# Layer norm, linear attention and sign-weight feed-forward gating the attention output

A Trainium2 kernel in raw Bass for eight cores, and a series of changes to it. Each change is traced through the code, then its result is given.

Each core normalises all 4096 rows of one batch in 32 steps, projects keys and values, and sums over all rows their products into `ps_kv` and the keys into `ps_ks`. Its own 2048 rows then go in two chunks of 1024 through 16 query heads, the output projection, 64 up units and 64 down units with sign weights. A gate then adds to `x` the attention output times a silu of the feed-forward result. Query, up and down weights pass through the six slots of `wring`; in chunk 0 the scalar engine makes the signs and sync stores them to `sgnS`, and chunk 1 loads them back. Five 32 KiB blocks of `big` are reused by successive phases, and the five engine programs are ordered only by explicit semaphore counts.

## The inputs

The reference program's inputs, by name, type and shape, before any split over the cores:

~~~text
L0_attn_hidden_states: float32 [4, 4096, 2048]
L0_attn_Wq: float32 [2048, 2048]
L0_attn_bq: float32 [2048]
L0_attn_Wk: float32 [512, 2048]
L0_attn_bk: float32 [512]
L0_attn_Wv: float32 [512, 2048]
L0_attn_bv: float32 [512]
L0_attn_Wo: float32 [2048, 2048]
L0_ffn_up_weight: float32 [8192, 2048]
L0_ffn_down_weight: float32 [2048, 8192]
L0_ffn_up_scale: float32 [8192]
L0_ffn_down_scale: float32 [2048]
L0_ffn_output_scale: float32 [1]
~~~

## The kernel

This version passes the check below.

~~~python
import numpy as np
from contextlib import ExitStack
import concourse.bass as bass
import concourse.mybir as mybir
from concourse.bass_utils import run_bass_kernel_spmd
F32 = mybir.dt.float32
BF16 = mybir.dt.bfloat16
AF = mybir.ActivationFunctionType
ALU = mybir.AluOpType
B, S, DM, H, KVH, DH = 4, 4096, 2048, 16, 4, 8192
KD = KVH * 128
DC = DM // 128
HC = DH // 128
G = H // KVH
T = S // 2
CT = 1024
NCH = T // CT
NSUB = S // 128
NOWN = T // 128
NG = DM // 512
TB = CT // 512
TT = CT // 128
NW = 6
NR = 4
UNITS = H + HC + HC
U0 = H
D0 = H + HC
NP = DM // 512
JQ = HC // 4
KB32 = 32768
def is_signed(u):
    return U0 <= u < UNITS
def is_query(u):
    return u % UNITS < U0
def query_loads(u):
    return sum(1 for v in range(u % NW, u + 1, NW) if is_query(v))
def sign_loads(u):
    return sum(1 for v in range(u % NW, u + 1, NW) if not is_query(v) and not is_signed(v))
def sign_stores(u):
    return sum(1 for v in range(u % NW, u + 1, NW) if is_signed(v))
def build():
    nc = bass.Bass("TRN2", target_bir_lowering=False)
    def ext(name, shape, kind="ExternalInput", dt=F32):
        return nc.dram_tensor(name, shape, dt, kind=kind)
    x_own = ext("x_own", [T, DM])
    x_oth = ext("x_oth", [T, DM])
    wq_pre = ext("wq_pre", [H, 128, DM])
    wo_pre = ext("wo_pre", [NP, 128, H * 512])
    up_pre = ext("up_pre", [HC, 128, DM])
    dn_pre = ext("dn_pre", [HC, 128, DM])
    wk_cm = ext("wk_cm", [128, DC * KD])
    wv_cm = ext("wv_cm", [128, DC * KD])
    bq_d = ext("bq_t", [128, H])
    bk_d = ext("bk_r", [1, KD])
    bv_d = ext("bv_r", [1, KD])
    us_d = ext("us_t", [128, HC])
    ds_d = ext("ds_r", [1, DM])
    os_d = ext("os_r", [1, 1])
    y_d = ext("y", [T, DM], "ExternalOutput")
    sgnS = ext("sgnS", [2 * HC, 128, DM], "Internal", BF16)
    xnS = ext("xnS", [128, DC * CT], "Internal", BF16)
    sS = ext("sS", [T // 128, NP, 128, 512], "Internal", BF16)
    with ExitStack() as top:
        def sem(name):
            return top.enter_context(nc.semaphore(name))
        def sb(name, shape, dt):
            return top.enter_context(nc.sbuf_tensor(name, shape, dt))
        ident = sb("ident", [128, 128], BF16)
        kvb = sb("kvb", [128, KD], BF16)
        ksbc = sb("ksbc", [128, KVH * 128], BF16)
        ksf = sb("ksf", [128, KVH], F32)
        ones_b = sb("ones_b", [128, 128], BF16)
        ceps5 = sb("ceps5", [128, 1], F32)
        ceps6 = sb("ceps6", [128, 1], F32)
        bq_t = sb("bq_tb", [128, H], F32)
        usc = sb("uscb", [128, HC], F32)
        os_bc = sb("os_bc", [128, 1], F32)
        bn24 = [sb(f"bn24_{i}", [128, 6 * NG], F32) for i in range(4)]
        mv = [sb(f"mv{i}", [128, 2], F32) for i in range(4)]
        lnv = [sb(f"lnv{i}", [128, 1], F32) for i in range(4)]
        rstd = [sb(f"rstd{i}", [128, 1], F32) for i in range(4)]
        negmr = [sb(f"negmr{i}", [128, 1], F32) for i in range(4)]
        wring = [sb(f"wring{i}", [128, DM], BF16) for i in range(NW)]
        raw_slab = sb("raw_slab", [128, NR * DM], BF16)
        big = sb("big", [128, 5 * KB32 // 2], BF16)
        def part(slab, byte0, nbytes, dt):
            piece = slab[:, byte0 // 2:(byte0 + nbytes) // 2]
            return piece if dt == BF16 else piece.bitcast(dt)
        def blk(k, byte0, nbytes, dt):
            return part(big, k * KB32 + byte0, nbytes, dt)
        raw = [part(raw_slab, i * 4096, 4096, BF16) for i in range(NR)]
        kb = [part(raw_slab, i * 2048, 2048, F32) for i in range(2)]
        ke = [part(raw_slab, 4096 + i * 2048, 2048, F32) for i in range(2)]
        sk_t = [part(raw_slab, 8192 + i * 1024, 1024, BF16) for i in range(2)]
        v_t = [part(raw_slab, 10240 + i * 1024, 1024, BF16) for i in range(2)]
        bk_bc = part(raw_slab, 12288, 2048, F32)
        bv_bc = part(raw_slab, 14336, 2048, F32)
        x_t = [blk(0, i * 8192, 8192, F32) for i in range(4)]
        xn_tm = [blk(1, i * 4096, 4096, BF16) for i in range(4)]
        xo = [blk(1, 16384 + i * 4096, 4096, BF16) for i in range(4)]
        wkb = blk(2, 0, 16384, BF16)
        wvb = blk(2, 16384, 16384, BF16)
        xn_first = blk(4, 0, KB32, BF16)
        xn_second_tmp = blk(3, 0, KB32, BF16)
        xn_second = blk(0, 0, KB32, BF16)
        xnT = [xn_first, xn_second]
        attn_t = blk(2, 0, KB32, BF16)
        wo_sl = [blk(3, i * 16384, 16384, BF16) for i in range(2)]
        e_q = [blk(1, i * 2048, 2048, F32) for i in range(4)]
        r_q = [blk(1, 8192 + i * 2048, 2048, F32) for i in range(4)]
        sq_t = [blk(1, 16384 + i * 1024, 1024, BF16) for i in range(4)]
        lnn = [blk(1, 20480 + i * 2048, 2048, F32) for i in range(2)]
        rec = [blk(1, 24576 + i * 2048, 2048, F32) for i in range(2)]
        s_st = [blk(1, 28672 + i * 1024, 1024, BF16) for i in range(4)]
        HBLK = [[0, 1, 2, 3], [4, 1, 2, 3]]
        def hid(c, j):
            return blk(HBLK[c][j // 16], (j % 16) * 2048, 2048, BF16)
        EBLK = [4, 0]
        dsb = [[blk(EBLK[c], i * 2048, 2048, F32) for i in range(2)] for c in range(2)]
        tb = [[blk(EBLK[c], 4096 + i * 2048, 2048, F32) for i in range(8)] for c in range(2)]
        s_ld = [[blk(EBLK[c], 20480 + i * 1024, 1024, BF16) for i in range(4)] for c in range(2)]
        x_ld = [[blk(EBLK[c], 24576 + i * 2048, 2048, F32) for i in range(4)] for c in range(2)]
        s_ld2 = [part(raw_slab, i * 1024, 1024, BF16) for i in range(4)]
        x_ld2 = [part(raw_slab, 4096 + i * 2048, 2048, F32) for i in range(4)]
        def gate_bufs(c, half):
            if c == 1 and half == 1:
                return s_ld2, x_ld2
            return s_ld[c], x_ld[c]
        with ExitStack() as pa:
            ps_tr = [pa.enter_context(nc.psum_tensor(f"ps_tr{i}", [128, DM], BF16))
                     for i in range(2)]
            ps_k = pa.enter_context(nc.psum_tensor("ps_k", [128, 512], F32))
            ps_v = pa.enter_context(nc.psum_tensor("ps_v", [128, 512], F32))
            ps_kv = pa.enter_context(nc.psum_tensor("ps_kv", [128, KD], F32))
            ps_ks = pa.enter_context(nc.psum_tensor("ps_ks", [128, KVH], F32))
        PS = [top.enter_context(nc.psum_tensor(f"psc{i}", [128, 512], F32)) for i in range(8)]
        RING = [PS[0:4], PS[4:8]]
        AUX = [PS[4:8], PS[0:4]]
        smalls_in = sem("smalls_in")
        ident_s = sem("ident_s")
        ones_s = sem("ones_s")
        wk_in = [sem(f"wk_in{i}") for i in range(4)]
        wv_in = [sem(f"wv_in{i}") for i in range(4)]
        x_in = [sem(f"x_in{i}") for i in range(4)]
        stats = sem("stats")
        aggr = sem("aggr")
        lnv_s = sem("lnv_s")
        rstd_s = sem("rstd_s")
        negmr_s = sem("negmr_s")
        xn_s = sem("xn_s")
        tr_s = sem("tr_s")
        fm_s = sem("fm_s")
        kps_s = sem("kps_s")
        vps_s = sem("vps_s")
        kb_s = sem("kb_s")
        kneg_s = sem("kneg_s")
        ke_s = sem("ke_s")
        sk_s = sem("sk_s")
        vt_s = sem("vt_s")
        kv_s = sem("kv_s")
        ksf_s = sem("ksf_s")
        kvb_s = sem("kvb_s")
        xn_out = sem("xn_out")
        xn_back = sem("xn_back")
        w_in = [sem(f"w_in{i}") for i in range(NW)]
        sg_in = [sem(f"sg_in{i}") for i in range(NW)]
        w_out = [sem(f"w_out{i}") for i in range(NW)]
        raw_in = [sem(f"raw_in{i}") for i in range(NR)]
        sgn_s = sem("sgn_s")
        unit_s = sem("unit_s")
        eq_s = sem("eq_s")
        rq_s = sem("rq_s")
        sq_s = sem("sq_s")
        nps_s = sem("nps_s")
        pm_s = sem("pm_s")
        lnn_s = sem("lnn_s")
        rec_s = sem("rec_s")
        attn_s = sem("attn_s")
        wo_in = [sem(f"wo_in{i}") for i in range(2)]
        wops_s = sem("wops_s")
        wev_s = sem("wev_s")
        s_out = [sem(f"s_out{i}") for i in range(4)]
        relu_s = sem("relu_s")
        dna_s = sem("dna_s")
        dsb_in = [sem(f"dsb_in{i}") for i in range(2)]
        s_in = [sem(f"s_in{i}") for i in range(4)]
        xr_in = [sem(f"xr_in{i}") for i in range(4)]
        tmul_s = sem("tmul_s")
        silu_s = sem("silu_s")
        gs_s = sem("gs_s")
        yadd_s = sem("yadd_s")
        y_out = [sem(f"y_out{i}") for i in range(8)]
        def xn_dst(st):
            if st < TT:
                return xn_first.rearrange("p (d t) -> p d t", d=DC)[:, :, st * 128:(st + 1) * 128]
            if st < NOWN:
                k = st - TT
                return xn_second_tmp.rearrange(
                    "p (d t) -> p d t", d=DC)[:, :, k * 128:(k + 1) * 128]
            return xo[st % 4].rearrange("p (d t) -> p d t", d=DC)
        def slot_free(e, u):
            if u >= NW:
                e.wait_ge(unit_s, u - NW + 1)
                if is_signed(u - NW):
                    e.wait_ge(w_out[u % NW], 16 * sign_stores(u - NW))
        def tensor_program(e):
            def transposes(st):
                e.wait_ge(xn_s, st + 1)
                if st == 0:
                    e.wait_ge(ident_s, 2)
                if st >= 2:
                    e.wait_ge(fm_s, st - 1)
                for dc in range(DC):
                    mm = e.transpose(ps_tr[st % 2][:, dc * 128:(dc + 1) * 128],
                                     xn_tm[st % 4][:, dc * 128:(dc + 1) * 128], ident[:])
                mm.then_inc(tr_s, 1)
            def kv_sum(st):
                p = st % 2
                e.wait_ge(sk_s, st + 1)
                e.wait_ge(vt_s, st + 1)
                if st == 0:
                    e.wait_ge(ones_s, 3)
                for kh in range(KVH):
                    first = st == 0 and kh == 0
                    final = st == NSUB - 1 and kh == KVH - 1
                    cols = slice(kh * 128, (kh + 1) * 128)
                    e.matmul(ps_kv[:, cols], sk_t[p][:, cols], v_t[p][:, cols],
                             start=first, stop=final, skip_group_check=True)
                    mm = e.matmul(ps_ks[:, kh:kh + 1], sk_t[p][:, cols], ones_b[:, 0:1],
                                  start=first, stop=final, skip_group_check=True)
                mm.then_inc(kv_s, 1)
            transposes(0)
            for st in range(NSUB):
                if st + 1 < NSUB:
                    transposes(st + 1)
                xd = xn_dst(st)
                e.wait_ge(fm_s, st + 1)
                if st >= 1:
                    e.wait_ge(kb_s, st)
                for dc in range(DC):
                    if st == 0 and dc % 4 == 0:
                        e.wait_ge(wk_in[dc // 4], 16)
                    mm = e.matmul(ps_k[:, :], xd[:, dc, :], wkb[:, dc * KD:(dc + 1) * KD],
                                  start=(dc == 0), stop=(dc == DC - 1))
                mm.then_inc(kps_s, 1)
                if st >= 1:
                    e.wait_ge(vt_s, st)
                for dc in range(DC):
                    if st == 0 and dc % 4 == 0:
                        e.wait_ge(wv_in[dc // 4], 16)
                    mm = e.matmul(ps_v[:, :], xd[:, dc, :], wvb[:, dc * KD:(dc + 1) * KD],
                                  start=(dc == 0), stop=(dc == DC - 1))
                mm.then_inc(vps_s, 1)
                if st >= 1:
                    kv_sum(st - 1)
            def weights_ready(c, u):
                g = c * UNITS + u
                if is_signed(g):
                    e.wait_ge(sgn_s, u - U0 + 1)
                elif is_query(g):
                    e.wait_ge(w_in[g % NW], 16 * query_loads(g))
                else:
                    e.wait_ge(sg_in[g % NW], 16 * sign_loads(g))
            def ring_unit(c, u):
                g = c * UNITS + u
                weights_ready(c, u)
                if u == 0 and c == 1:
                    e.wait_ge(xn_back, 16)
                if u < 2:
                    if c == 0:
                        e.wait_ge(fm_s, NSUB)
                    else:
                        e.wait_ge(tmul_s, 28)
                elif u - 2 < H:
                    e.wait_ge(rq_s, 2 * (c * H + u - 1))
                    e.wait_ge(eq_s, 2 * (c * H + u - 1))
                else:
                    e.wait_ge(relu_s, 2 * (c * HC + u - 1 - U0))
                for dc in range(DC):
                    for b in range(TB):
                        mm = e.matmul(RING[c][(u % 2) * 2 + b][:, :],
                                      wring[g % NW][:, dc * 128:(dc + 1) * 128],
                                      xnT[c][:, dc * CT + b * 512:dc * CT + (b + 1) * 512],
                                      start=(dc == 0), stop=(dc == DC - 1))
                mm.then_inc(unit_s, 1)
            def attn_tail(c, f):
                n = c * H + f
                kh = f // G
                cols = slice(kh * 128, (kh + 1) * 128)
                if f == 0 and c == 0:
                    e.wait_ge(kvb_s, 5)
                    e.wait_ge(kb_s, NSUB)
                    e.wait_ge(vt_s, NSUB)
                elif f == 0:
                    e.wait_ge(tmul_s, 32)
                for b in range(TB):
                    e.wait_ge(sq_s, 2 * n + b + 1)
                    if f >= 1:
                        e.wait_ge(lnn_s, 2 * (n - 1) + b + 1)
                    e.matmul(AUX[c][2 + b][:, :], ksbc[:, cols], sq_t[(f % 2) * 2 + b],
                             start=True, stop=True).then_inc(nps_s, 1)
                for b in range(TB):
                    if f >= 1:
                        e.wait_ge(attn_s, 2 * (n - 1) + b + 1)
                    e.matmul(AUX[c][b][:, :], kvb[:, cols], sq_t[(f % 2) * 2 + b],
                             start=True, stop=True).then_inc(pm_s, 1)
            def down_half(c, q, half):
                g = c * UNITS + D0 + q
                p, jq = q // JQ, q % JQ
                banks = AUX[c] if half == 0 else RING[c]
                if half == 0:
                    weights_ready(c, D0 + q)
                if p == 0:
                    e.wait_ge(relu_s, 2 * (c * HC + 4 * jq + 4))
                if jq == 0:
                    if p >= 1:
                        e.wait_ge(tmul_s, c * 32 + (p - 1) * 8 + half * 4 + 4)
                    elif half == 0:
                        e.wait_ge(wev_s, 32 * (c + 1))
                    else:
                        e.wait_ge(relu_s, 2 * HC * (c + 1))
                for jj in range(4):
                    j = jq * 4 + jj
                    h = hid(c, j)
                    for t in range(4):
                        col = (half * 4 + t) * 128
                        mm = e.matmul(banks[t][:, :], h[:, col:col + 128],
                                      wring[g % NW][:, jj * 512:(jj + 1) * 512],
                                      start=(j == 0), stop=(j == HC - 1))
                if half == 1:
                    mm.then_inc(unit_s, 1)
                elif jq == JQ - 1:
                    mm.then_inc(dna_s, 1)
            for c in range(NCH):
                for f in range(H):
                    ring_unit(c, f)
                    if c == 0 and f == 0:
                        kv_sum(NSUB - 1)
                    if f >= 1:
                        attn_tail(c, f - 1)
                ring_unit(c, U0)
                attn_tail(c, H - 1)
                ring_unit(c, U0 + 1)
                for nb in range(NP):
                    e.wait_ge(wo_in[nb % 2], 16 * (c * 2 + nb // 2 + 1))
                    for t in range(TT):
                        m = nb * TT + t
                        if m == 0:
                            e.wait_ge(attn_s, 2 * H * (c + 1))
                            e.wait_ge(lnn_s, 2 * H * (c + 1))
                        elif m >= 4:
                            e.wait_ge(wev_s, c * 32 + m - 3)
                        for h in range(H):
                            mm = e.matmul(AUX[c][m % 4][:, :],
                                          attn_t[:, h * CT + t * 128:h * CT + (t + 1) * 128],
                                          wo_sl[nb % 2][:, h * 512:(h + 1) * 512],
                                          start=(h == 0), stop=(h == H - 1))
                        mm.then_inc(wops_s, 1)
                for u in range(U0 + 2, D0):
                    ring_unit(c, u)
                for q in range(HC):
                    down_half(c, q, 0)
                    if q >= 1:
                        down_half(c, q - 1, 1)
                down_half(c, HC - 1, 1)
        def vector_program(e):
            def ln_stats(st):
                sl = st % 4
                e.wait_ge(x_in[sl], 16 * (st // 4 + 1))
                if st >= 4:
                    e.wait_ge(negmr_s, st - 3)
                    e.wait_ge(lnv_s, st - 3)
                for g in range(NG):
                    e.bn_stats(bn24[sl][:, g * 6:(g + 1) * 6],
                               x_t[sl][:, g * 512:(g + 1) * 512]).then_inc(stats, 1)
                e.wait_ge(stats, NG * (st + 1))
                e.bn_aggr(mv[sl][:], bn24[sl][:]).then_inc(aggr, 1)
            def ln_shift(st):
                sl = st % 4
                e.wait_ge(rstd_s, st + 1)
                if st >= 4:
                    e.wait_ge(xn_s, st - 3)
                e.scalar_tensor_tensor(negmr[sl][:], mv[sl][:, 0:1], -1.0, rstd[sl][:],
                                       ALU.mult, ALU.mult).then_inc(negmr_s, 1)
            def to_features(st):
                e.wait_ge(tr_s, st + 1)
                if st >= NOWN + 4:
                    e.wait_ge(vps_s, st - 3)
                e.tensor_copy(xn_dst(st), ps_tr[st % 2][:, :].rearrange(
                    "p (d t) -> p d t", d=DC)).then_inc(fm_s, 1)
            e.memset(ones_b[:], 1.0).then_inc(ones_s, 1)
            e.memset(ceps5[:], 1e-5).then_inc(ones_s, 1)
            e.memset(ceps6[:], 1e-6).then_inc(ones_s, 1)
            for st in range(3):
                ln_stats(st)
                ln_shift(st)
            to_features(0)
            for st in range(NSUB):
                p = st % 2
                if st + 1 < NSUB:
                    to_features(st + 1)
                if st + 3 < NSUB:
                    ln_stats(st + 3)
                e.wait_ge(kps_s, st + 1)
                if st == 0:
                    e.wait_ge(smalls_in, 16 * 5)
                if st >= 2:
                    e.wait_ge(sk_s, st - 1)
                e.tensor_tensor(kb[p], ps_k[:, :], bk_bc, ALU.add).then_inc(kb_s, 1)
                e.wait_ge(kb_s, st + 1)
                e.tensor_scalar_min(ke[p], kb[p], 0.0).then_inc(kneg_s, 1)
                if st + 3 < NSUB:
                    ln_shift(st + 3)
                e.wait_ge(ke_s, st + 1)
                if st >= 2:
                    e.wait_ge(kv_s, st - 1)
                e.scalar_tensor_tensor(sk_t[p], kb[p], 0.0, ke[p],
                                       ALU.max, ALU.add).then_inc(sk_s, 1)
                e.wait_ge(vps_s, st + 1)
                e.tensor_tensor(v_t[p], ps_v[:, :], bv_bc, ALU.add).then_inc(vt_s, 1)
            def q_act(c, f):
                n = c * H + f
                e.wait_ge(unit_s, c * UNITS + f + 1)
                for b in range(TB):
                    i = (f % 2) * 2 + b
                    if f >= 2:
                        e.wait_ge(sq_s, 2 * (n - 2) + b + 1)
                    if b == 1:
                        e.wait_ge(eq_s, 2 * n + 1)
                    e.tensor_scalar(r_q[i], RING[c][i][:, :], bq_t[:, f:f + 1], 0.0,
                                    ALU.add, ALU.max).then_inc(rq_s, 1)
                for b in range(TB):
                    i = (f % 2) * 2 + b
                    e.wait_ge(eq_s, 2 * n + 2 - b)
                    e.wait_ge(rq_s, 2 * n + b + 1)
                    if f >= 2:
                        e.wait_ge(pm_s, 2 * (n - 2) + b + 1)
                    e.scalar_tensor_tensor(sq_t[i], e_q[i], 1.0, r_q[i],
                                           ALU.min, ALU.add).then_inc(sq_s, 1)
            def attn_scale(c, f):
                n = c * H + f
                for b in range(TB):
                    e.wait_ge(rec_s, 2 * n + b + 1)
                    e.wait_ge(pm_s, 2 * n + b + 1)
                    e.tensor_tensor(attn_t[:, f * CT + b * 512:f * CT + (b + 1) * 512],
                                    AUX[c][b][:, :], rec[b], ALU.mult).then_inc(attn_s, 1)
            def relu(c, u):
                j = u - U0
                e.wait_ge(unit_s, c * UNITS + u + 1)
                if c == 1 and j == 0:
                    for k in range(8):
                        e.wait_ge(y_out[k], 16 * NP)
                if j == 16:
                    for k in range(4):
                        e.wait_ge(s_out[k], 16 * 8 * (c + 1))
                for b in range(TB):
                    e.tensor_scalar(hid(c, j)[:, b * 512:(b + 1) * 512],
                                    RING[c][(u % 2) * 2 + b][:, :], usc[:, j:j + 1], 0.0,
                                    ALU.mult, ALU.max).then_inc(relu_s, 1)
            def gate(c, p, half):
                grp = (c * NP + p) * 2 + half
                banks = AUX[c] if half == 0 else RING[c]
                if half == 0:
                    e.wait_ge(dna_s, c * NP + p + 1)
                    e.wait_ge(dsb_in[p % 2], 16 * (c * 2 + p // 2 + 1))
                else:
                    e.wait_ge(unit_s, c * UNITS + D0 + (p + 1) * JQ)
                for t in range(4):
                    k = half * 4 + t
                    if c * NP + p >= 1:
                        e.wait_ge(y_out[k], 16 * (c * NP + p))
                    e.tensor_tensor(tb[c][k], banks[t][:, :], dsb[c][p % 2],
                                    ALU.mult).then_inc(tmul_s, 1)
                for t in range(4):
                    k = half * 4 + t
                    e.wait_ge(silu_s, grp * 4 + t + 1)
                    e.wait_ge(s_in[t], 16 * (grp + 1))
                    e.tensor_tensor(tb[c][k], tb[c][k], gate_bufs(c, half)[0][t],
                                    ALU.mult).then_inc(gs_s, 1)
                for t in range(4):
                    k = half * 4 + t
                    e.wait_ge(gs_s, grp * 4 + t + 1)
                    e.wait_ge(xr_in[t], 16 * (grp + 1))
                    e.tensor_tensor(tb[c][k], tb[c][k], gate_bufs(c, half)[1][t],
                                    ALU.add).then_inc(yadd_s, 1)
            for c in range(NCH):
                for f in range(H):
                    q_act(c, f)
                    if c == 0 and f == 0:
                        e.wait_ge(kv_s, NSUB)
                        e.tensor_copy(kvb[:], ps_kv[:, :]).then_inc(kvb_s, 1)
                        e.tensor_copy(ksf[:], ps_ks[:, :]).then_inc(ksf_s, 1)
                        e.wait_ge(ksf_s, 1)
                        for kh in range(KVH):
                            e.tensor_scalar(ksbc[:, kh * 128:(kh + 1) * 128], ones_b[:],
                                            ksf[:, kh:kh + 1], None,
                                            ALU.mult).then_inc(kvb_s, 1)
                    if f >= 1:
                        attn_scale(c, f - 1)
                relu(c, U0)
                attn_scale(c, H - 1)
                for u in range(U0 + 1, D0):
                    relu(c, u)
                for p in range(NP):
                    gate(c, p, 0)
                    gate(c, p, 1)
        def scalar_program(e):
            def ln_rstd(st):
                sl = st % 4
                e.wait_ge(aggr, st + 1)
                if st >= 4:
                    e.wait_ge(negmr_s, st - 3)
                e.activation(lnv[sl][:], mv[sl][:, 1:2], AF.Ln, bias=ceps5[:]).then_inc(lnv_s, 1)
                e.wait_ge(lnv_s, st + 1)
                e.activation(rstd[sl][:], lnv[sl][:], AF.Exp, scale=-0.5).then_inc(rstd_s, 1)
            def ln_apply(st):
                sl = st % 4
                e.wait_ge(negmr_s, st + 1)
                if st >= 4:
                    e.wait_ge(tr_s, st - 3)
                e.activation(xn_tm[sl], x_t[sl], AF.Identity,
                             scale=rstd[sl][:], bias=negmr[sl][:]).then_inc(xn_s, 1)
            e.dma_start(bq_t[:], bq_d[:, :]).then_inc(smalls_in, 16)
            e.dma_start(usc[:], us_d[:, :]).then_inc(smalls_in, 16)
            e.dma_start(os_bc[:], os_d[0:1, :].broadcast_to([128, 1])).then_inc(smalls_in, 16)
            e.dma_start(bk_bc, bk_d[0:1, :].broadcast_to([128, KD])).then_inc(smalls_in, 16)
            e.dma_start(bv_bc, bv_d[0:1, :].broadcast_to([128, KD])).then_inc(smalls_in, 16)
            e.wait_ge(ones_s, 3)
            for st in range(3):
                ln_rstd(st)
                ln_apply(st)
            for st in range(NSUB):
                if st + 3 < NSUB:
                    ln_rstd(st + 3)
                e.wait_ge(kneg_s, st + 1)
                e.activation(ke[st % 2], ke[st % 2], AF.Exp).then_inc(ke_s, 1)
                if st + 3 < NSUB:
                    ln_apply(st + 3)
            def q_exp(c, f):
                n = c * H + f
                e.wait_ge(unit_s, c * UNITS + f + 1)
                if c == 0 and f == 0:
                    e.wait_ge(smalls_in, 16 * 5)
                for b in (1, 0):
                    i = (f % 2) * 2 + b
                    if f >= 2:
                        e.wait_ge(sq_s, 2 * (n - 2) + b + 1)
                    if b == 0:
                        e.wait_ge(rq_s, 2 * n + 1)
                    e.activation(e_q[i], RING[c][i][:, :], AF.Exp,
                                 bias=bq_t[:, f:f + 1]).then_inc(eq_s, 1)
            def recip(c, f):
                n = c * H + f
                for b in range(TB):
                    e.wait_ge(nps_s, 2 * n + b + 1)
                    if n >= 1:
                        e.wait_ge(rec_s, 2 * (n - 1) + b + 1)
                    e.activation(lnn[b], AUX[c][2 + b][:, :], AF.Ln,
                                 bias=ceps6[:]).then_inc(lnn_s, 1)
                for b in range(TB):
                    e.wait_ge(lnn_s, 2 * n + b + 1)
                    if n >= 1:
                        e.wait_ge(attn_s, 2 * (n - 1) + b + 1)
                    e.activation(rec[b], lnn[b], AF.Exp, scale=-1.0).then_inc(rec_s, 1)
            def sign(u):
                r = u - U0
                e.wait_ge(raw_in[r % NR], 16 * (r // NR + 1))
                slot_free(e, u)
                e.sign(wring[u % NW][:], raw[r % NR]).then_inc(sgn_s, 1)
            def silu(c, p, half):
                grp = (c * NP + p) * 2 + half
                for t in range(4):
                    k = half * 4 + t
                    e.wait_ge(tmul_s, grp * 4 + t + 1)
                    e.activation(tb[c][k], tb[c][k], AF.Silu, scale=os_bc[:]).then_inc(silu_s, 1)
            for c in range(NCH):
                for f in range(H):
                    q_exp(c, f)
                    if f >= 1:
                        recip(c, f - 1)
                    if c == 0 and f + NW >= U0:
                        sign(f + NW)
                recip(c, H - 1)
                if c == 0:
                    sign(U0 + NW)
                    sign(U0 + 1 + NW)
                for m in range(NP * TT):
                    i = c * 32 + m
                    e.wait_ge(wops_s, i + 1)
                    if i >= 4:
                        e.wait_ge(s_out[m % 4], 16 * (i // 4))
                    e.copy(s_st[m % 4], AUX[c][m % 4][:, :]).then_inc(wev_s, 1)
                if c == 0:
                    for u in range(U0 + 2 + NW, D0 + NW):
                        sign(u)
                for q in range(HC):
                    if q % JQ == JQ - 2:
                        silu(c, q // JQ, 0)
                    if c == 0 and q + NW < HC:
                        sign(D0 + q + NW)
                    if q % JQ == JQ - 1:
                        silu(c, q // JQ, 1)
        def gpsimd_program(e):
            def w_load(c, f):
                g = c * UNITS + f
                slot_free(e, g)
                e.dma_start(wring[g % NW][:], wq_pre[f, :, :]).then_inc(w_in[g % NW], 16)
            def wo_load(c, nb):
                if nb >= 2:
                    e.wait_ge(wops_s, c * 32 + (nb - 1) * TT)
                elif c == 0:
                    e.wait_ge(xn_out, 16)
                    e.wait_ge(vps_s, NOWN)
                else:
                    e.wait_ge(unit_s, UNITS)
                e.dma_start(wo_sl[nb % 2], wo_pre[nb, :, :]).then_inc(wo_in[nb % 2], 16)
            def raw_load(r):
                if r >= NR:
                    e.wait_ge(sgn_s, r - NR + 1)
                else:
                    e.wait_ge(kv_s, NSUB)
                src = up_pre[r, :, :] if r < HC else dn_pre[r - HC, :, :]
                e.dma_start(raw[r % NR], src).then_inc(raw_in[r % NR], 16)
            for i in range(4):
                cols = slice(i * 4 * KD, (i + 1) * 4 * KD)
                e.dma_start(wkb[:, cols], wk_cm[:, cols]).then_inc(wk_in[i], 16)
            e.memset(ident[:], 0.0).then_inc(ident_s, 1)
            e.wait_ge(ident_s, 1)
            e.affine_select(out=ident[:], in_=ident[:], compare_op=ALU.not_equal,
                            fill=1.0, base=0, pattern=[[-1, 128]],
                            channel_multiplier=1).then_inc(ident_s, 1)
            for i in range(4):
                cols = slice(i * 4 * KD, (i + 1) * 4 * KD)
                e.dma_start(wvb[:, cols], wv_cm[:, cols]).then_inc(wv_in[i], 16)
            e.wait_ge(fm_s, 8)
            for f in range(NW):
                w_load(0, f)
            wo_load(0, 0)
            wo_load(0, 1)
            for r in range(NR):
                raw_load(r)
            for f in range(NW, H):
                w_load(0, f)
            for r in range(NR, NR + 8):
                raw_load(r)
            wo_load(0, 2)
            wo_load(0, 3)
            for r in range(NR + 8, 2 * HC):
                raw_load(r)
            for f in range(NW + 2):
                w_load(1, f)
            wo_load(1, 0)
            for f in range(NW + 2, NW + 6):
                w_load(1, f)
            wo_load(1, 1)
            for f in range(NW + 6, H):
                w_load(1, f)
            wo_load(1, 2)
            wo_load(1, 3)
        def sync_program(e):
            def x_load(st):
                sl = st % 4
                src = x_own if st < NOWN else x_oth
                r0 = (st % NOWN) * 128
                if st >= 4:
                    e.wait_ge(xn_s, st - 3)
                    e.wait_ge(aggr, st - 3)
                e.dma_start(x_t[sl], src[r0:r0 + 128, :]).then_inc(x_in[sl], 16)
            def sign_store(u):
                e.wait_ge(sgn_s, u - U0 + 1)
                e.dma_start(sgnS[u - U0, :, :], wring[u % NW][:]).then_inc(w_out[u % NW], 16)
            def sign_load(u):
                g = UNITS + u
                slot_free(e, g)
                e.wait_ge(w_out[u % NW], 16 * sign_stores(u))
                e.dma_start(wring[g % NW][:], sgnS[u - U0, :, :]).then_inc(sg_in[g % NW], 16)
            def unit_step(c, u):
                if c == 0:
                    sign_store(u)
                else:
                    sign_load(u)
            def s_store(c, m):
                nb, t = m // TT, m % TT
                e.wait_ge(wev_s, c * 32 + m + 1)
                e.dma_start(sS[c * TT + t, nb, :, :], s_st[m % 4]).then_inc(s_out[m % 4], 16)
            def rows(c, half, t):
                r0 = c * CT + (half * 4 + t) * 128
                return slice(r0, r0 + 128)
            def gate_loads(c, p, half):
                grp = (c * NP + p) * 2 + half
                cols = slice(p * 512, (p + 1) * 512)
                if p == 0 and half == 0:
                    e.wait_ge(unit_s, c * UNITS + D0)
                    for k in range(4):
                        e.wait_ge(s_out[k], 16 * 8 * (c + 1))
                if half == 0:
                    if c * NP + p >= 2:
                        e.wait_ge(tmul_s, (c * NP + p - 1) * 8)
                    e.dma_start(dsb[c][p % 2],
                                ds_d[0:1, cols].broadcast_to([128, 512])).then_inc(
                                    dsb_in[p % 2], 16)
                sl, xl = gate_bufs(c, half)
                before = grp if c == 0 or grp == 8 else grp - 1
                if before >= 1:
                    e.wait_ge(yadd_s, before * 4)
                for t in range(4):
                    e.dma_start(sl[t], sS[c * TT + half * 4 + t, p, :, :]).then_inc(
                        s_in[t], 16)
                    e.dma_start(xl[t], x_own[rows(c, half, t), cols]).then_inc(
                        xr_in[t], 16)
            def y_stores(c, p, half):
                grp = (c * NP + p) * 2 + half
                cols = slice(p * 512, (p + 1) * 512)
                for t in range(4):
                    k = half * 4 + t
                    e.wait_ge(yadd_s, grp * 4 + t + 1)
                    e.dma_start(y_d[rows(c, half, t), cols], tb[c][k]).then_inc(y_out[k], 16)
            x_load(0)
            e.wait_ge(wk_in[1], 16)
            x_load(1)
            e.wait_ge(wk_in[3], 16)
            x_load(2)
            e.wait_ge(wv_in[1], 16)
            x_load(3)
            e.wait_ge(wv_in[3], 16)
            for st in range(NSUB):
                if st == NOWN:
                    e.wait_ge(fm_s, NOWN)
                    e.dma_start(xnS[:, :], xn_second_tmp).then_inc(xn_out, 16)
                if st + 4 < NSUB:
                    x_load(st + 4)
            for c in range(NCH):
                for u in range(U0, U0 + 8):
                    unit_step(c, u)
                for m in range(NP * TT):
                    s_store(c, m)
                for u in range(U0 + 8, D0):
                    unit_step(c, u)
                for q in range(HC):
                    p, jq = q // JQ, q % JQ
                    unit_step(c, D0 + q)
                    if jq == 6 and p >= 1:
                        y_stores(c, p - 1, 0)
                        if c == 0:
                            gate_loads(c, p - 1, 1)
                    if jq == 9 and p >= 1:
                        y_stores(c, p - 1, 1)
                    if jq == 12:
                        gate_loads(c, p, 0)
                        if c == 1:
                            gate_loads(c, p, 1)
                    if c == 0 and q == HC - 4:
                        e.wait_ge(unit_s, D0 + 3 * JQ + 4)
                        e.dma_start(xn_second, xnS[:, :]).then_inc(xn_back, 16)
                y_stores(c, NP - 1, 0)
                if c == 0:
                    gate_loads(c, NP - 1, 1)
                y_stores(c, NP - 1, 1)
            for k in range(8):
                e.wait_ge(y_out[k], 16 * NP * NCH)
        with nc.Block() as block:
            block.tensor(tensor_program)
            block.vector(vector_program)
            block.scalar(scalar_program)
            block.gpsimd(gpsimd_program)
            block.sync(sync_program)
    return nc
def _host_layout(inputs):
    x = np.asarray(inputs["L0_attn_hidden_states"])
    Wq = np.asarray(inputs["L0_attn_Wq"])
    Wo = np.asarray(inputs["L0_attn_Wo"])
    up = np.asarray(inputs["L0_ffn_up_weight"])
    dn = np.asarray(inputs["L0_ffn_down_weight"])
    shared = dict(
        wq_pre=np.ascontiguousarray(
            Wq.reshape(H, 128, DC, 128).transpose(0, 3, 2, 1).reshape(H, 128, DM)),
        wo_pre=np.ascontiguousarray(
            Wo.reshape(NP, 512, H, 128).transpose(0, 3, 2, 1).reshape(NP, 128, H * 512)),
        up_pre=np.ascontiguousarray(
            up.reshape(HC, 128, DC, 128).transpose(0, 3, 2, 1).reshape(HC, 128, DM)),
        dn_pre=np.ascontiguousarray(
            dn.T.reshape(JQ, 4, 128, NP, 512).transpose(3, 0, 2, 1, 4).reshape(HC, 128, DM)),
        wk_cm=np.ascontiguousarray(
            np.asarray(inputs["L0_attn_Wk"]).T.reshape(DC, 128, KD)
            .transpose(1, 0, 2).reshape(128, DC * KD)),
        wv_cm=np.ascontiguousarray(
            np.asarray(inputs["L0_attn_Wv"]).T.reshape(DC, 128, KD)
            .transpose(1, 0, 2).reshape(128, DC * KD)),
        bq_t=np.ascontiguousarray(np.asarray(inputs["L0_attn_bq"]).reshape(H, 128).T),
        bk_r=np.ascontiguousarray(np.asarray(inputs["L0_attn_bk"]).reshape(1, KD)),
        bv_r=np.ascontiguousarray(np.asarray(inputs["L0_attn_bv"]).reshape(1, KD)),
        us_t=np.ascontiguousarray(
            np.asarray(inputs["L0_ffn_up_scale"]).reshape(HC, 128).T),
        ds_r=np.ascontiguousarray(
            np.asarray(inputs["L0_ffn_down_scale"]).reshape(1, DM)),
        os_r=np.ascontiguousarray(
            np.asarray(inputs["L0_ffn_output_scale"]).reshape(1, 1)),
    )
    in_maps = []
    for c in range(2 * B):
        b, h = c // 2, c % 2
        m = dict(shared)
        m["x_own"] = np.ascontiguousarray(x[b, h * T:(h + 1) * T])
        m["x_oth"] = np.ascontiguousarray(x[b, (1 - h) * T:(2 - h) * T])
        in_maps.append(m)
    return in_maps
def kernel(**inputs):
    in_maps = _host_layout(inputs)
    nc = build()
    res = run_bass_kernel_spmd(nc, in_maps, core_ids=list(range(2 * B)))
    y = np.empty((B, S, DM), dtype=np.float32)
    for c in range(2 * B):
        b, h = c // 2, c % 2
        y[b, h * T:(h + 1) * T] = res.results[c]["y"]
    return y
~~~

## The check

Each version is built for the chip and then run in the instruction-level simulator with its race detector on. The run must end, and the outputs must be finite and agree with the reference within bounds. A version can fail by a data race (a PSUM bank conflict among them), a semaphore race, a deadlock, NaN or inf, wrong values, a read of memory that it has not written, or a refusal by the build. The simulator fills memory that was never written with NaN and refuses most reads of bytes that still belong to an earlier tile.

## Change 1, to the kernel above

~~~diff
--- before.py
+++ after.py
@@ -120,12 +120,6 @@
         tb = [[blk(EBLK[c], 4096 + i * 2048, 2048, F32) for i in range(8)] for c in range(2)]
         s_ld = [[blk(EBLK[c], 20480 + i * 1024, 1024, BF16) for i in range(4)] for c in range(2)]
         x_ld = [[blk(EBLK[c], 24576 + i * 2048, 2048, F32) for i in range(4)] for c in range(2)]
-        s_ld2 = [part(raw_slab, i * 1024, 1024, BF16) for i in range(4)]
-        x_ld2 = [part(raw_slab, 4096 + i * 2048, 2048, F32) for i in range(4)]
-        def gate_bufs(c, half):
-            if c == 1 and half == 1:
-                return s_ld2, x_ld2
-            return s_ld[c], x_ld[c]
         with ExitStack() as pa:
             ps_tr = [pa.enter_context(nc.psum_tensor(f"ps_tr{i}", [128, DM], BF16))
                      for i in range(2)]
@@ -475,13 +469,13 @@
                     k = half * 4 + t
                     e.wait_ge(silu_s, grp * 4 + t + 1)
                     e.wait_ge(s_in[t], 16 * (grp + 1))
-                    e.tensor_tensor(tb[c][k], tb[c][k], gate_bufs(c, half)[0][t],
+                    e.tensor_tensor(tb[c][k], tb[c][k], s_ld[c][t],
                                     ALU.mult).then_inc(gs_s, 1)
                 for t in range(4):
                     k = half * 4 + t
                     e.wait_ge(gs_s, grp * 4 + t + 1)
                     e.wait_ge(xr_in[t], 16 * (grp + 1))
-                    e.tensor_tensor(tb[c][k], tb[c][k], gate_bufs(c, half)[1][t],
+                    e.tensor_tensor(tb[c][k], tb[c][k], x_ld[c][t],
                                     ALU.add).then_inc(yadd_s, 1)
             for c in range(NCH):
                 for f in range(H):
@@ -647,13 +641,13 @@
             wo_load(0, 3)
             for r in range(NR + 8, 2 * HC):
                 raw_load(r)
-            for f in range(NW + 2):
+            for f in range(NW + 4):
                 w_load(1, f)
             wo_load(1, 0)
-            for f in range(NW + 2, NW + 6):
+            for f in range(NW + 4, NW + 7):
                 w_load(1, f)
             wo_load(1, 1)
-            for f in range(NW + 6, H):
+            for f in range(NW + 7, H):
                 w_load(1, f)
             wo_load(1, 2)
             wo_load(1, 3)
@@ -699,14 +693,12 @@
                     e.dma_start(dsb[c][p % 2],
                                 ds_d[0:1, cols].broadcast_to([128, 512])).then_inc(
                                     dsb_in[p % 2], 16)
-                sl, xl = gate_bufs(c, half)
-                before = grp if c == 0 or grp == 8 else grp - 1
-                if before >= 1:
-                    e.wait_ge(yadd_s, before * 4)
+                if grp >= 1:
+                    e.wait_ge(yadd_s, grp * 4)
                 for t in range(4):
-                    e.dma_start(sl[t], sS[c * TT + half * 4 + t, p, :, :]).then_inc(
+                    e.dma_start(s_ld[c][t], sS[c * TT + half * 4 + t, p, :, :]).then_inc(
                         s_in[t], 16)
-                    e.dma_start(xl[t], x_own[rows(c, half, t), cols]).then_inc(
+                    e.dma_start(x_ld[c][t], x_own[rows(c, half, t), cols]).then_inc(
                         xr_in[t], 16)
             def y_stores(c, p, half):
                 grp = (c * NP + p) * 2 + half
@@ -715,14 +707,8 @@
                     k = half * 4 + t
                     e.wait_ge(yadd_s, grp * 4 + t + 1)
                     e.dma_start(y_d[rows(c, half, t), cols], tb[c][k]).then_inc(y_out[k], 16)
-            x_load(0)
-            e.wait_ge(wk_in[1], 16)
-            x_load(1)
-            e.wait_ge(wk_in[3], 16)
-            x_load(2)
-            e.wait_ge(wv_in[1], 16)
-            x_load(3)
-            e.wait_ge(wv_in[3], 16)
+            for st in range(4):
+                x_load(st)
             for st in range(NSUB):
                 if st == NOWN:
                     e.wait_ge(fm_s, NOWN)
@@ -741,20 +727,16 @@
                     unit_step(c, D0 + q)
                     if jq == 6 and p >= 1:
                         y_stores(c, p - 1, 0)
-                        if c == 0:
-                            gate_loads(c, p - 1, 1)
+                        gate_loads(c, p - 1, 1)
                     if jq == 9 and p >= 1:
                         y_stores(c, p - 1, 1)
                     if jq == 12:
                         gate_loads(c, p, 0)
-                        if c == 1:
-                            gate_loads(c, p, 1)
                     if c == 0 and q == HC - 4:
                         e.wait_ge(unit_s, D0 + 3 * JQ + 4)
                         e.dma_start(xn_second, xnS[:, :]).then_inc(xn_back, 16)
                 y_stores(c, NP - 1, 0)
-                if c == 0:
-                    gate_loads(c, NP - 1, 1)
+                gate_loads(c, NP - 1, 1)
                 y_stores(c, NP - 1, 1)
             for k in range(8):
                 e.wait_ge(y_out[k], 16 * NP * NCH)
~~~

This change drops `s_ld2`, `x_ld2` and `gate_bufs` so that every gate half uses `s_ld` and `x_ld`, moves the second half's loads, removes the waits between the first x loads, and reorders chunk 1's weight loads. Two things are to be checked: whether each `gate_loads` call is issued only after the last reads of its buffers, and whether `sync_program` reaches it without waiting on work that needs it.

A `gate` half raises `yadd_s` four times, by adds that follow its products, so `e.wait_ge(yadd_s, grp * 4)` stands for every `s_ld` and `x_ld` read of all groups before `grp`. The first call of a chunk also waits `unit_s` for `c * UNITS + D0`, 80 or 224, after the last unit that streams `xnT[c]`, whose block holds the chunk's buffers. Each load finds its bytes free.

`gate_loads(c, p - 1, 1)` stands behind `y_stores(c, p - 1, 0)`, which awaits the same half-0 adds; their inputs were loaded at `jq == 12` of the pass before. The `unit_step` ahead, `q = 16p + 6`, needs the ring slot of down unit `16p`, whose half 1 needs `tmul_s` from the previous half 1. `gate` issues those products before its `s_in` wait, so no step needs the load.

The four early `x_load` calls fill separate slots with separate `x_in`. `w_load(1, 12)` awaits `unit_s` 151, seven chunk-1 query units whose weights are already queued, so `wo_load(1, 1)` is reached.

Verdict: it passes the check.

Result: the version passed the check.

## Change 2, to the kernel above

~~~diff
--- before.py
+++ after.py
@@ -122,8 +122,10 @@
         x_ld = [[blk(EBLK[c], 24576 + i * 2048, 2048, F32) for i in range(4)] for c in range(2)]
         s_ld2 = [part(raw_slab, i * 1024, 1024, BF16) for i in range(4)]
         x_ld2 = [part(raw_slab, 4096 + i * 2048, 2048, F32) for i in range(4)]
-        def gate_bufs(c, half):
-            if c == 1 and half == 1:
+        def own_bufs(c, p, half):
+            return half == 1 and (c == 1 or p == NP - 1)
+        def gate_bufs(c, p, half):
+            if own_bufs(c, p, half):
                 return s_ld2, x_ld2
             return s_ld[c], x_ld[c]
         with ExitStack() as pa:
@@ -145,6 +147,7 @@
         stats = sem("stats")
         aggr = sem("aggr")
         lnv_s = sem("lnv_s")
+        warm_s = sem("warm_s")
         rstd_s = sem("rstd_s")
         negmr_s = sem("negmr_s")
         xn_s = sem("xn_s")
@@ -231,7 +234,7 @@
                 mm.then_inc(kv_s, 1)
             transposes(0)
             for st in range(NSUB):
-                if st + 1 < NSUB:
+                if 1 <= st < NSUB - 1:
                     transposes(st + 1)
                 xd = xn_dst(st)
                 e.wait_ge(fm_s, st + 1)
@@ -243,6 +246,8 @@
                     mm = e.matmul(ps_k[:, :], xd[:, dc, :], wkb[:, dc * KD:(dc + 1) * KD],
                                   start=(dc == 0), stop=(dc == DC - 1))
                 mm.then_inc(kps_s, 1)
+                if st == 0:
+                    transposes(1)
                 if st >= 1:
                     e.wait_ge(vt_s, st)
                 for dc in range(DC):
@@ -391,10 +396,12 @@
             e.memset(ones_b[:], 1.0).then_inc(ones_s, 1)
             e.memset(ceps5[:], 1e-5).then_inc(ones_s, 1)
             e.memset(ceps6[:], 1e-6).then_inc(ones_s, 1)
-            for st in range(3):
+            ln_stats(0)
+            ln_shift(0)
+            to_features(0)
+            for st in range(1, 3):
                 ln_stats(st)
                 ln_shift(st)
-            to_features(0)
             for st in range(NSUB):
                 p = st % 2
                 if st + 1 < NSUB:
@@ -475,13 +482,13 @@
                     k = half * 4 + t
                     e.wait_ge(silu_s, grp * 4 + t + 1)
                     e.wait_ge(s_in[t], 16 * (grp + 1))
-                    e.tensor_tensor(tb[c][k], tb[c][k], gate_bufs(c, half)[0][t],
+                    e.tensor_tensor(tb[c][k], tb[c][k], gate_bufs(c, p, half)[0][t],
                                     ALU.mult).then_inc(gs_s, 1)
                 for t in range(4):
                     k = half * 4 + t
                     e.wait_ge(gs_s, grp * 4 + t + 1)
                     e.wait_ge(xr_in[t], 16 * (grp + 1))
-                    e.tensor_tensor(tb[c][k], tb[c][k], gate_bufs(c, half)[1][t],
+                    e.tensor_tensor(tb[c][k], tb[c][k], gate_bufs(c, p, half)[1][t],
                                     ALU.add).then_inc(yadd_s, 1)
             for c in range(NCH):
                 for f in range(H):
@@ -526,6 +533,7 @@
             e.dma_start(bk_bc, bk_d[0:1, :].broadcast_to([128, KD])).then_inc(smalls_in, 16)
             e.dma_start(bv_bc, bv_d[0:1, :].broadcast_to([128, KD])).then_inc(smalls_in, 16)
             e.wait_ge(ones_s, 3)
+            e.activation(rec[0][:, 0:1], ceps5[:], AF.Ln).then_inc(warm_s, 1)
             for st in range(3):
                 ln_rstd(st)
                 ln_apply(st)
@@ -647,13 +655,13 @@
             wo_load(0, 3)
             for r in range(NR + 8, 2 * HC):
                 raw_load(r)
-            for f in range(NW + 2):
+            for f in range(NW + 4):
                 w_load(1, f)
             wo_load(1, 0)
-            for f in range(NW + 2, NW + 6):
+            for f in range(NW + 4, NW + 7):
                 w_load(1, f)
             wo_load(1, 1)
-            for f in range(NW + 6, H):
+            for f in range(NW + 7, H):
                 w_load(1, f)
             wo_load(1, 2)
             wo_load(1, 3)
@@ -699,10 +707,12 @@
                     e.dma_start(dsb[c][p % 2],
                                 ds_d[0:1, cols].broadcast_to([128, 512])).then_inc(
                                     dsb_in[p % 2], 16)
-                sl, xl = gate_bufs(c, half)
-                before = grp if c == 0 or grp == 8 else grp - 1
+                sl, xl = gate_bufs(c, p, half)
+                before = grp - 1 if own_bufs(c, p, half) or (c == 1 and p >= 1) else grp
                 if before >= 1:
                     e.wait_ge(yadd_s, before * 4)
+                if own_bufs(c, p, half):
+                    e.wait_ge(sgn_s, 2 * HC)
                 for t in range(4):
                     e.dma_start(sl[t], sS[c * TT + half * 4 + t, p, :, :]).then_inc(
                         s_in[t], 16)
@@ -741,20 +751,18 @@
                     unit_step(c, D0 + q)
                     if jq == 6 and p >= 1:
                         y_stores(c, p - 1, 0)
-                        if c == 0:
+                        if not own_bufs(c, p - 1, 1):
                             gate_loads(c, p - 1, 1)
                     if jq == 9 and p >= 1:
                         y_stores(c, p - 1, 1)
                     if jq == 12:
                         gate_loads(c, p, 0)
-                        if c == 1:
+                        if own_bufs(c, p, 1):
                             gate_loads(c, p, 1)
                     if c == 0 and q == HC - 4:
                         e.wait_ge(unit_s, D0 + 3 * JQ + 4)
                         e.dma_start(xn_second, xnS[:, :]).then_inc(xn_back, 16)
                 y_stores(c, NP - 1, 0)
-                if c == 0:
-                    gate_loads(c, NP - 1, 1)
                 y_stores(c, NP - 1, 1)
             for k in range(8):
                 e.wait_ge(y_out[k], 16 * NP * NCH)
~~~

This change gives the last gate half of chunk 0 the `raw_slab` buffers, adds a first `Ln` into `rec[0]`, and reorders early layer-norm steps and chunk 1's weight loads. Two things are to be checked: whether `gate_loads` writes `s_ld2` and `x_ld2` only after every earlier reader of those bytes, by waits that can be met, and whether the write to `rec[0]` is ordered against `xo[2]`, which shares its bytes.

`s_ld2` and `x_ld2` cover bytes 0 to 12287 of `raw_slab`, which are `raw[0]` to `raw[2]`. `e.wait_ge(sgn_s, 2 * HC)` awaits all 128 signs, every reader of them included; the last needs down unit 57 and a store that sync has issued, so it is met. `rec[0]` and `xo[2]` both start at byte 24576 of block 1. Vector first writes `xo[2]` at `st` 18, after `tr_s` 19 and so `xn_s` 19, which scalar raises behind the `Ln` in its FIFO.

The counts of `s_in` decide. At `jq == 12` of chunk 0's `p = 3`, sync issues groups 6 and 7. Both wait `yadd_s` for 24, the second also `sgn_s`; neither awaits the other's landing, and no load that sync issues after them is awaited before vector's read, as chunk 1's sign loads are. Both add 16 to `s_in[0]`, from 96, and vector waits for 16 * 7 = 112 before it reads `s_ld[0][0]`.

The Trainium skill, "DMA: Bandwidth & Descriptors", states that a later DMA's early engine completions can fill such a count. Group 7's increments can release vector while parts of group 6's tile are missing.

Verdict: it fails with a semaphore race.

Result: the version failed with a semaphore race.

~~~text
SemaphoreRace: DVE (I-14743) waits for semaphore $180 s_in0 >= 112, which can be met by SP (I-18168) (incremented it to 112) and also by SP (I-18178) (incremented it to 128): on hardware the wait may pass after either.
~~~

## Change 3, on top of change 1

~~~diff
--- before.py
+++ after.py
@@ -641,13 +641,11 @@
             wo_load(0, 3)
             for r in range(NR + 8, 2 * HC):
                 raw_load(r)
-            for f in range(NW + 4):
+            for f in range(NW):
                 w_load(1, f)
             wo_load(1, 0)
-            for f in range(NW + 4, NW + 7):
-                w_load(1, f)
             wo_load(1, 1)
-            for f in range(NW + 7, H):
+            for f in range(NW, H):
                 w_load(1, f)
             wo_load(1, 2)
             wo_load(1, 3)
@@ -727,7 +725,8 @@
                     unit_step(c, D0 + q)
                     if jq == 6 and p >= 1:
                         y_stores(c, p - 1, 0)
-                        gate_loads(c, p - 1, 1)
+                        if c == 0:
+                            gate_loads(c, p - 1, 1)
                     if jq == 9 and p >= 1:
                         y_stores(c, p - 1, 1)
                     if jq == 12:
~~~

This change issues both first `wo_load` calls of chunk 1 after `NW` query loads, and puts the `gate_loads(c, p - 1, 1)` call at `jq == 6` under `c == 0`. Two things are to be checked: whether `wo_load(1, 0)` and `wo_load(1, 1)` write `wo_sl` only after the last reads of `hid` there, and whether every `gate(c, p, 1)` has a load that raises `s_in` and `xr_in` for it.

`wo_sl` fills block 3, where `hid(0, 48)` to `hid(0, 63)` lie. Both moved calls wait `unit_s` for `UNITS`, 144: 16 query, 64 up and 64 down units, and the last down units are the last readers. `w_load(1, 5)` ahead of them waits for the same 144, so the first place holds.

Each `gate_loads` call adds 16 to every `s_in[t]`, and group `grp` awaits `16 * (grp + 1)`. In chunk 1, groups 8, 10, 12 and 14 load at `jq == 12` and group 15 after the loop; the call for 9, 11 and 13 is now skipped. After group 8, `s_in[0]` is 9 * 16 = 144 and `yadd_s` is 36.

Vector enters `gate(1, 0, 1)`, group 9, makes its products and waits `s_in[0]` for 160. Sync, at `jq == 9` of `p = 1`, enters `y_stores(1, 0, 1)` and waits `yadd_s` for 37. That add stands behind vector's wait. The next call that raises `s_in[0]`, `gate_loads(1, 1, 0)` at `jq == 12`, stands behind sync's wait. The circle is closed.

Verdict: it deadlocks.

Result: the version deadlocked.

~~~text
DeadlockException: Deadlock detected!
simulate(): machine quiescent with 5 timeline(s) still parked — deadlock:
  Core 0: DVE waits for SP, SP waits for DVE.
  Core 0: DVE is stuck at I-15359 (EventSemaphore, just before kernel.py:472): s_in0 (Sem179) is 144 and must be >= 160. SP I-18582 (DMACopy, kernel.py:697) would add 16, but comes 20 instructions after I-18562, where SP is stuck; 3 more instructions would add to it.
  Core 0: SP is stuck at I-18562 (EventSemaphore, just before kernel.py:707): yadd_s (Sem190) is 36 and must be >= 37. DVE I-15372 (TensorTensor, kernel.py:478) would add 1, but comes 13 instructions after I-15359, where DVE is stuck; 27 more instructions would add to it.
[cut]
~~~
